# A change to a kernel

A Trainium2 kernel in Tile for eight cores. Each change is traced through the code before it is run; then its result is given, and at the end why.

## The inputs

From the reference program:

~~~python
kernel_name = 'mk_adj_preln_d1_adj_r2_6c73da'
_drawn_inputs = setup_float32
def setup_float32(seed: int=0):
    np.random.seed(seed)
    _w = jnp.asarray
    def _rec_inputs():
        import jax
        import jax.numpy as jnp
        _gk = jax.random.key(0)
        x = -0.0005207 + 1.001 * jax.random.normal(jax.random.fold_in(_gk, 1), (16, 512, 128), jnp.float32)
        _a = jax.random.bernoulli(jax.random.fold_in(_gk, 2), 0.03125, (16, 512, 512))
        _a = jnp.logical_or(_a, jnp.swapaxes(_a, -1, -2))
        _a = jnp.logical_or(_a, jnp.eye(512, dtype=bool))
        _af = _a.astype(jnp.float32)
        _af = _af * jax.random.uniform(jax.random.fold_in(_gk, 3), (16, 512, 512), jnp.float32, 0.05, 1)
        adj = _af
        return (x, adj)
    x, adj = _rec_inputs()
    def _L0_gnn_setup():
        import jax, jax.numpy as jnp
        import numpy as np
        B, N, F = (8, 512, 128)
        OUT, REL = (128, 16)
        NADJ = 7
        key = jax.random.key(0)
        k0, k1, k2, k3, k4 = jax.random.split(key, 5)
        features = jax.random.normal(k0, (B, N, F), dtype=jnp.float32)
        A1 = jax.random.uniform(k1, (B, N, N), dtype=jnp.float32)
        A2 = jax.random.uniform(k2, (B, N, N), dtype=jnp.float32)
        W = jax.random.normal(k3, (NADJ, F + REL, OUT), dtype=jnp.float32) * 0.05
        W_edges = jnp.ones((NADJ, REL), dtype=jnp.float32)
        b = jax.random.uniform(k4, (N, OUT), dtype=jnp.float32, minval=-0.05, maxval=0.05)
        return {'features': features, 'A1': A1, 'A2': A2, 'W': W, 'W_edges': W_edges, 'b': b}
    _L0_gnn_all = _L0_gnn_setup()
    _L0_gnn_in = {k: v for k, v in _L0_gnn_all.items() if k in ('W', 'W_edges', 'b')}
    del _L0_gnn_all
    return {'x': x, 'adj': adj, 'L0_gnn_W': _L0_gnn_in['W'], 'L0_gnn_W_edges': _L0_gnn_in['W_edges'], 'L0_gnn_b': _L0_gnn_in['b']}
def setup_float32(seed=0):
    import zlib
    import numpy as np
    out = dict(_drawn_inputs(seed))
    spreads = {'L0_gnn_W_edges': (1.0, 0.2)}
    factors = {'L0_gnn_b': 8.0}
    for name, (base, spread) in spreads.items():
        noise = np.random.default_rng([zlib.crc32(name.encode()), seed]).standard_normal(out[name].shape)
        drawn = base * np.exp(spread * noise) if base else spread * noise
        out[name] = jnp.asarray(drawn.astype(out[name].dtype))
    for name, factor in factors.items():
        out[name] = (out[name] * factor).astype(out[name].dtype)
    return out
def setup_inputs():
    return {k: jnp.asarray(v).astype(jnp.bfloat16) for k, v in setup_float32(0).items()}
~~~

## The kernel

This version passes the check below.

~~~python
import concourse.bass as bass
from concourse import mybir
from concourse.libnrt import (
    PhysicalAddress,
    get_dma_mask_from_physical,
    logical_to_physical_core_id,
)
F32 = mybir.dt.float32
BF = mybir.dt.bfloat16
ACT = mybir.ActivationFunctionType
ALU = mybir.AluOpType
ENG = mybir.EngineType
AX = mybir.AxisListType
CORES = ("core_b", "core_a", "hbm")
SLOT = [r & 1 | (r & 4) >> 1 | (r & 2) << 1 for r in range(8)]
ADJ = (0, 1, 3, 4)
EYE = (2, 5, 6)
def input_shard_spec():
    return {"x": (CORES, None, None), "adj": (CORES, None, None)}
def kernel(tc, ins, outs):
    nc = tc.nc
    x, adj, W, We, b = (ins[k] for k in ("x", "adj", "L0_gnn_W", "L0_gnn_W_edges", "L0_gnn_b"))
    out = outs[0]
    NB, N, F, R, T = 2, 512, 128, 7, 4
    from contextlib import ExitStack
    with ExitStack() as st:
        const = st.enter_context(tc.tile_pool(name="const", bufs=1))
        big = st.enter_context(tc.tile_pool(name="big", bufs=1))
        psM = st.enter_context(tc.tile_pool(name="psM", bufs=4, space=bass.MemoryType.PSUM))
        psO = st.enter_context(tc.tile_pool(name="psO", bufs=4, space=bass.MemoryType.PSUM))
        xs = big.tile([128, NB, T, F], BF, name="xs")
        A = [big.tile([128, T, N], BF, name=f"A{i}") for i in range(NB)]
        Wm = const.tile([128, R, 128], BF, name="Wm")
        Wr = const.tile([16, R, 128], BF, name="Wr")
        WeT = const.tile([16, R], BF, name="WeT")
        bs = const.tile([128, T, 128], BF, name="bs")
        warm = const.tile([128, 128], BF, name="warm")
        ident = const.tile([128, 128], BF, name="ident")
        ones = const.tile([128, 1], BF, name="ones")
        eps = const.tile([128, 1], F32, name="eps")
        rs = [const.tile([128, 4, 32], BF, name=f"rs{i}") for i in range(NB)]
        WeB = const.tile([16, 4, 128], BF, name="WeB")
        cz = const.tile([128, 512], BF, name="cz")
        ccol = const.tile([128, 3], F32, name="ccol")
        sts = const.tile([128, NB, T, 6], F32, name="sts")
        mv = const.tile([128, NB, T, 2], F32, name="mv")
        std = const.tile([128, NB, T], F32, name="std")
        rstd = const.tile([128, NB, T], F32, name="rstd")
        nmr = const.tile([128, NB, T], F32, name="nmr")
        xb = big.tile([128, NB, T, F], BF, name="xb")
        h = [big.tile([128, T, F], BF, name=f"h{i}") for i in range(NB)]
        hT = [big.tile([128, N], BF, name=f"hT{i}") for i in range(NB)]
        AT = [big.tile([128, T, T, 128], BF, name=f"AT{i}") for i in range(NB)]
        G1 = [big.tile([128, N], BF, name=f"G1{i}") for i in range(NB)]
        G2 = [big.tile([128, T, 128], BF, name=f"G2{i}") for i in range(NB)]
        rsT = [big.tile([128, 128], BF, name=f"rsT{i}") for i in range(NB)]
        er = [[big.tile([128, N], BF, name=f"er{i}{k}") for k in range(3)] for i in range(NB)]
        em = [[big.tile([128, N], BF, name=f"em{i}{k}") for k in range(2)] for i in range(NB)]
        ae = [big.tile([128, 4, 4, 128], BF, name=f"ae{i}") for i in range(NB)]
        ah = [big.tile([128, 2, 2, 128], BF, name=f"ah{i}") for i in range(NB)]
        hy = [big.tile([128, T, F], BF, name=f"hy{i}") for i in range(NB)]
        PIECES = [(i, q, 2) for i in range(NB) for q in (0, 2)]
        am = [big.tile([128, 2, F], BF, name=f"am{k}") for k in range(4)]
        om = [big.tile([128, 2, F], BF, name=f"om{k}") for k in range(4)]
        gath = [big.tile([128, 8, 2, F], BF, name=f"gath{k}") for k in range(4)]
        mine = [g[:, 0] for g in gath]
        cp = big.tile([128, 3, N], BF, name="cp")
        acc = const.tile([128, NB, 3], F32, name="acc")
        sp = [big.tile([128, 3, N], BF, name=f"sp{i}") for i in range(NB)]
        with tc.manual_schedule(engines={ENG.PE, ENG.DVE, ENG.Activation, ENG.Pool, ENG.SP}), ExitStack() as st2:
            def ld_x(eng, i):
                eng.dma_start(xs[:, i], x[i].rearrange("(p t) f -> p t f", t=T))
            def ld_a(eng, i, q):
                eng.dma_start(A[i][:, 2 * q : 2 * q + 2, :], adj[i].rearrange("(p t) m -> p t m", t=T)[:, 2 * q : 2 * q + 2, :])
            ld_x(nc.sync, 0)
            for t in range(T):
                nc.sync.dma_start(A[0][:, t, :], adj[0].rearrange("(p t) m -> p t m", t=T)[:, t, :])
            ld_x(nc.sync, 1)
            with nc.allow_non_contiguous_dma(reason="tiny"):
                nc.sync.dma_start(WeT[:], We.rearrange("r d -> d r"))
            nc.sync.dma_start(Wr[:], W[:, F : F + 16, :].rearrange("r d o -> d r o"))
            nc.sync.dma_start(Wm[:], W[:, 0:F, :].rearrange("r f o -> f r o"))
            ld_a(nc.sync, 1, 0)
            ld_a(nc.sync, 1, 1)
            nc.sync.dma_start(bs[:], b.rearrange("(p t) o -> p t o", t=T))
            nc.vector.memset(warm[:], 0.0)
            nc.vector.memset(eps[:], 1e-5)
            nc.gpsimd.memset(ident[:], 0.0)
            nc.gpsimd.affine_select(
                out=ident[:], in_=ident[:], compare_op=ALU.not_equal, fill=1.0, base=0,
                pattern=[[-1, 128]], channel_multiplier=1,
            )
            nc.gpsimd.memset(ones[:], 1.0)
            nc.gpsimd.memset(WeB[:], 0.0)
            for i in range(NB):
                nc.gpsimd.memset(rs[i][:], 0.0)
            ow = out.rearrange("(c i) (p t) o -> c i p t o", i=NB, t=T)
            cc = st2.enter_context(
                tc.collective(
                    replica_groups=[list(range(8))], shared_outs=[g[:, 1:] for g in gath], sems=2 * len(PIECES)
                )
            )
            def mtile(shape, dt, name):
                return psM.tile(shape, dt, name=name, tag="m")
            pw = mtile([128, N], F32, "pw")
            for _ in range(6):
                nc.tensor.matmul(
                    pw[:].rearrange("p (a c) -> p a c", a=4), lhsT=warm[:],
                    rhs=warm[:].unsqueeze(1).to_broadcast([128, 4, 128]), start=True, stop=True,
                )
            def bn(i, ts):
                for t in ts:
                    nc.vector.bn_stats(sts[:, i, t, :], xs[:, i, t, :])
            def aggr(i, ts):
                for t in ts:
                    nc.vector.bn_aggr(mv[:, i, t, :], sts[:, i, t, :])
            def sqrt(i, a, c):
                nc.scalar.activation(std[:, i, a:c], mv[:, i, a:c, 1], ACT.Sqrt, bias=eps[:], scale=1.0)
            def recip(i, a, c):
                nc.vector.reciprocal(rstd[:, i, a:c], std[:, i, a:c])
            def shift(i, a, c):
                nc.vector.scalar_tensor_tensor(nmr[:, i, a:c], mv[:, i, a:c, 0], -1.0, rstd[:, i, a:c], op0=ALU.mult, op1=ALU.mult)
            def norm(i, ts):
                for t in ts:
                    nc.scalar.activation(h[i][:, t, :], xs[:, i, t, :], ACT.Relu, bias=nmr[:, i, t : t + 1], scale=rstd[:, i, t : t + 1])
            P = {}
            def at_pe(i, q):
                if (i, q) != (1, 0):
                    pt = psO.tile([128, T, 2, 128], BF, name="pt", tag="o")
                else:
                    pt = mtile([128, T, 2, 128], BF, "pt")
                P["at", i, q] = pt
                for t in range(2):
                    for t1 in range(T):
                        nc.tensor.transpose(pt[:, t1, t, :], A[i][:, 2 * q + t, t1::4], ident[:])
            def at_ev(i, q):
                (nc.scalar.copy if (i, q) == (0, 0) else nc.vector.tensor_copy)(AT[i][:, :, 2 * q : 2 * q + 2, :], P["at", i, q][:])
            def rs2_pe(i):
                pr = P["rs", i]
                for t1 in range(T):
                    nc.tensor.matmul(pr[:, 1, t1 : t1 + 1], lhsT=sp[i][:, 2, t1::4], rhs=ones[:], start=True, stop=True)
            def asum(i):
                nc.gpsimd.tensor_tensor(sp[i][:, 0:2], A[i][:, 0:2, :], A[i][:, 2:4, :], op=ALU.add)
                nc.gpsimd.tensor_tensor(sp[i][:, 2], sp[i][:, 0], sp[i][:, 1], op=ALU.add)
            def rs1_dve(i, ts):
                for t in ts:
                    nc.vector.tensor_scalar(cp[:, t], A[i][:, t, :], 1.0, 0.0, op0=ALU.mult, op1=ALU.add, accum_out=acc[:, i, t : t + 1])
            def rs1_pe(i):
                P["rs", i] = pr = psO.tile([128, 2, 4], F32, name="pr", tag="o")
                for t in range(1 + 2 * i, T):
                    for t1 in range(T):
                        nc.tensor.matmul(pr[:, 0, t : t + 1], lhsT=AT[i][:, t1, t, :], rhs=ones[:], start=(t1 == 0), stop=(t1 == T - 1))
            def rs_ev(i):
                a = 1 + 2 * i
                nc.vector.tensor_copy(
                    rs[i][:, :, a:8], P["rs", i][:].rearrange("p d t -> p (d t)")[:, a:8].unsqueeze(1).to_broadcast([128, 4, 8 - a])
                )
            def rst_pe(i):
                P["rt", i] = pq = psO.tile([128, 128], BF, name="pq", tag="o")
                nc.tensor.transpose(pq[:], rs[i][:].rearrange("p g d -> p (g d)"), ident[:])
            def rst_ev(i):
                (nc.vector.tensor_copy, nc.scalar.copy)[i](rsT[i][:], P["rt", i][:])
            def ht_pe(i):
                P["ht", i] = ph = mtile([128, N], BF, "ph")
                for t in (0, 1, 3, 2):
                    nc.tensor.transpose(ph[:, t * 128 : (t + 1) * 128], h[i][:, t, :], ident[:])
            def ht_ev(i):
                nc.scalar.copy(hT[i][:], P["ht", i][:])
            def g2_pe(i, ts=range(T)):
                if 0 in ts:
                    P["g2", i] = mtile([128, N], F32, "pg2")
                pg = P["g2", i]
                for t in ts:
                    nc.tensor.matmul(pg[:], lhsT=h[i][:, t, :], rhs=A[i][:, t, :], start=(t == 0), stop=(t == T - 1))
            def g1_pe(i, a=0, c=T):
                P["g1", i, a] = pg = mtile([128, N], F32, "pg1")
                for t in range(T):
                    nc.tensor.matmul(pg[:, 0 : 128 * (c - a)], lhsT=h[i][:, t, :], rhs=AT[i][:, t, a:c].rearrange("j t p -> j (t p)"), start=(t == 0), stop=(t == T - 1))
            def g2_ev(i):
                nc.scalar.copy(G2[i][:], P["g2", i][:].rearrange("f (p t) -> f t p", t=T))
            def g1_ev(i, a=0, c=T, b=0):
                nc.scalar.copy(G1[i][:, 128 * a : 128 * c], P["g1", i, b][:, 128 * (a - b) : 128 * (c - b)])
            def eye_pe(i, k):
                P["e", i, k] = po = mtile([128, N], F32, "pe")
                nc.tensor.matmul(po[:], lhsT=Wm[:, EYE[k], :], rhs=hT[i][:], start=True, stop=True)
            def eye_ev(i, k):
                nc.scalar.activation(er[i][k][:], P["e", i, k][:], ACT.Identity, bias=ccol[:, k : k + 1], scale=1.0)
            def eye_max(i):
                nc.vector.tensor_tensor(em[i][0][:], er[i][0][:], er[i][1][:], op=ALU.max)
            def eye_last(i):
                nc.vector.tensor_tensor(em[i][1][:], em[i][0][:], er[i][2][:], op=ALU.max)
            def em_pe(i):
                if i == 0:
                    pf = psO.tile([128, T, 128], BF, name="pf", tag="o")
                else:
                    pf = mtile([128, T, 128], BF, "pf")
                P["em", i] = pf
                for t in range(T):
                    nc.tensor.transpose(pf[:, t, :], em[i][1][:, t * 128 : (t + 1) * 128], ident[:])
            def bias(i):
                for t in range(T):
                    P["o", i, t] = psO.tile([128, 4, 128], F32, name="po", tag="o")
                    if (i, t) == (0, 0):
                        adj_pe(0, 0)
                for t in range(T):
                    nc.tensor.matmul(
                        P["o", i, t][:].rearrange("p r o -> p (r o)"), lhsT=rsT[i][32 * t : 32 * t + 32, :],
                        rhs=cz[32 * t : 32 * t + 32, :], start=(i, t) != (0, 0), stop=(i, t) == (0, 0),
                    )
            def adj_pe(i, t, part=(0, 1)):
                po, first = P["o", i, t], (i, t) == (0, 0)
                if 0 in part:
                    nc.tensor.matmul(po[:, 2:4, :].rearrange("p r o -> p (r o)"), lhsT=G2[i][:, t, :], rhs=Wm[:, 3:5, :].rearrange("f r o -> f (r o)"), start=first, stop=False)
                if 1 in part:
                    nc.tensor.matmul(po[:, 0:2, :].rearrange("p r o -> p (r o)"), lhsT=G1[i][:, t * 128 : (t + 1) * 128], rhs=Wm[:, 0:2, :].rearrange("f r o -> f (r o)"), start=False, stop=not first)
            def adj_red(i, t):
                nc.vector.tensor_reduce(am[2 * i + t // 2][:, t % 2, :], P["o", i, t][:].rearrange("p r o -> p o r"), axis=AX.X, op=ALU.max)
            def adj_ev(i, t):
                nc.scalar.copy(ae[i][:, t], P["o", i, t][:])
            def adj_max1(i, t, step):
                if step == 0:
                    nc.vector.tensor_tensor(ah[i][:, t % 2], ae[i][:, t, 0:2, :], ae[i][:, t, 2:4, :], op=ALU.max)
                else:
                    nc.vector.tensor_tensor(am[2 * i + t // 2][:, t % 2, :], ah[i][:, t % 2, 0, :], ah[i][:, t % 2, 1, :], op=ALU.max)
            def fin_max(k, a=0, c=2):
                i, t0, n = PIECES[k]
                nc.vector.tensor_tensor(om[k][:, a:c], P["em", i][:, t0 + a : t0 + c, :], am[k][:, a:c], op=ALU.max)
            def fin_add(k, a=0, c=2):
                i, t0, n = PIECES[k]
                nc.vector.tensor_tensor(mine[k][:, a:c], om[k][:, a:c], xb[:, i, t0 + a : t0 + c, :], op=ALU.add)
            def hy_norm(i, ts):
                for t in ts:
                    nc.vector.tensor_scalar(hy[i][:, t, :], xs[:, i, t, :], mv[:, i, t, 0:1], rstd[:, i, t : t + 1], op0=ALU.subtract, op1=ALU.mult)
            def hy_relu(i, a, c):
                nc.vector.tensor_scalar(h[i][:, a:c, :], hy[i][:, a:c, :], 0.0, None, op0=ALU.max)
            bn(0, (0, 1))
            aggr(0, (0, 1))
            sqrt(0, 0, 2)
            bn(0, (2, 3))
            recip(0, 0, 2)
            aggr(0, (2, 3))
            sqrt(0, 2, 4)
            hy_norm(0, (0, 1))
            recip(0, 2, 4)
            hy_relu(0, 0, 2)
            shift(0, 2, 4)
            hy_norm(0, (3,))
            norm(0, (2,))
            at_pe(0, 0)
            hy_relu(0, 3, 4)
            at_ev(0, 0)
            at_pe(0, 1)
            at_ev(0, 1)
            for g, r in enumerate(ADJ):
                nc.gpsimd.tensor_copy(WeB[:, g, 4 * (g // 2) :: 33], WeT[:, r : r + 1].to_broadcast([16, 4]))
            asum(0)
            asum(1)
            nc.gpsimd.tensor_tensor(xb[:, 0], xs[:, 0], bs[:], op=ALU.add)
            g2_pe(0, (0, 1))
            pc = psO.tile([128, 3], F32, name="pc", tag="o")
            for k, r in enumerate(EYE):
                nc.tensor.matmul(pc[:, k : k + 1], lhsT=Wr[:, r, :], rhs=WeT[:, r : r + 1], start=True, stop=True)
            pz = psO.tile([128, 512], F32, name="pz", tag="o")
            for g, r in enumerate(ADJ):
                nc.tensor.matmul(pz[:, g * 128 : (g + 1) * 128], lhsT=WeB[:, g, :], rhs=Wr[:, r, :], start=True, stop=True)
            nc.scalar.copy(cz[:], pz[:])
            ht_pe(0)
            ht_ev(0)
            g2_pe(0, (2, 3))
            bn(1, range(T))
            aggr(1, range(T))
            rs1_dve(0, (0,))
            nc.vector.tensor_copy(ccol[:], pc[:])
            sqrt(1, 0, 4)
            g2_ev(0)
            recip(1, 0, 4)
            shift(1, 0, 4)
            g1_pe(0)
            g1_ev(0)
            norm(1, (0, 1, 2))
            rs1_pe(0)
            hy_norm(1, (3,))
            nc.vector.tensor_copy(rs[0][:, :, 0:1], acc[:, 0, 0:1].unsqueeze(1).to_broadcast([128, 4, 1]))
            hy_relu(1, 3, 4)
            rs1_dve(1, (0,))
            at_pe(1, 0)
            at_ev(1, 0)
            at_pe(1, 1)
            rs2_pe(0)
            rs_ev(0)
            at_ev(1, 1)
            eye_pe(0, 0)
            eye_ev(0, 0)
            eye_pe(0, 1)
            eye_ev(0, 1)
            rst_pe(0)
            rst_ev(0)
            rs1_dve(1, (1, 2))
            nc.gpsimd.tensor_copy(rs[1][:, :, 0:3], acc[:, 1].unsqueeze(1).to_broadcast([128, 4, 3]))
            nc.gpsimd.tensor_tensor(xb[:, 1], xs[:, 1], bs[:], op=ALU.add)
            ht_pe(1)
            ht_ev(1)
            eye_pe(0, 2)
            eye_ev(0, 2)
            bias(0)
            adj_pe(0, 1)
            adj_pe(0, 2)
            adj_pe(0, 3)
            eye_max(0)
            adj_red(0, 0)
            eye_pe(1, 0)
            adj_red(0, 1)
            adj_ev(0, 3)
            eye_ev(1, 0)
            eye_last(0)
            for k in (1, 2):
                eye_pe(1, k)
                eye_ev(1, k)
            rs1_pe(1)
            rs2_pe(1)
            g2_pe(1, (0,))
            em_pe(0)
            g2_pe(1, (1,))
            adj_red(0, 2)
            rs_ev(1)
            adj_max1(0, 3, 0)
            for t in range(2):
                fin_max(0, t, t + 1)
            adj_max1(0, 3, 1)
            for t in range(2):
                fin_add(0, t, t + 1)
            g2_pe(1, (2,))
            rst_pe(1)
            g2_pe(1, (3,))
            rst_ev(1)
            g2_ev(1)
            for t in range(2):
                fin_max(1, t, t + 1)
            eye_max(1)
            for t in range(2):
                fin_add(1, t, t + 1)
            eye_last(1)
            g1_pe(1, 0, 2)
            g1_ev(1, 0, 1)
            g1_ev(1, 1, 2)
            bias(1)
            adj_pe(1, 0)
            adj_pe(1, 1)
            g1_pe(1, 2, 4)
            em_pe(1)
            g1_ev(1, 2, 3, 2)
            g1_ev(1, 3, 4, 2)
            for part in range(2):
                for t in (2, 3):
                    adj_pe(1, t, (part,))
            adj_ev(1, 2)
            adj_red(1, 0)
            adj_red(1, 1)
            fin_max(2, 0, 1)
            fin_max(2, 1, 2)
            fin_add(2, 0, 1)
            fin_add(2, 1, 2)
            adj_red(1, 3)
            adj_max1(1, 2, 0)
            fin_max(3, 1, 2)
            adj_max1(1, 2, 1)
            fin_add(3, 1, 2)
            fin_max(3, 0, 1)
            fin_add(3, 0, 1)
            def sends(k, q):
                if k == 2 and SLOT[q] == 1:
                    return [slice(0, 2)]
                return [slice(t, t + 1) for t in ((1, 0) if k == 3 else (0, 1))]
            for arm in tc.SwitchCoreId([ENG.Pool, ENG.SP], n=512):
                rank = arm.logical % 8
                base = arm.logical - rank
                node = arm.node_id_4
                phys = [logical_to_physical_core_id(base + q, node, trn_type="TRN2") for q in range(8)]
                dst = PhysicalAddress.from_phys(phys[0], node_id=node)
                masks = [get_dma_mask_from_physical(p, phys[0]) for p in phys]
                bits = [bin(m).count("1") for m in masks]
                if rank == 0:
                    cc.wait_entry_barrier(synchronizes=[g[:, 1:] for g in gath])
                    order = [(k, a, c) for k in range(4) for a, c in ((0, 1), (1, 4), (4, 8))]
                    order.insert(8, order.pop(9))
                    order.insert(1, order.pop(3))
                    for k, a, c in order:
                        i, t0, n = PIECES[k]
                        if c > 1:
                            cc.wait_inc(
                                cc.sems[2 * k + a // 4], sum(bits[q] * len(sends(k, q)) for q in range(1, 8) if a <= SLOT[q] < c),
                                acquire=[gath[k][:, max(a, 1) : c]],
                            )
                        nc.sync.dma_start(
                            ow[a:c, i, :, t0 : t0 + n].rearrange("c p t o -> p c t o"), gath[k][:, a:c],
                        )
                else:
                    for k, (i, t0, n) in enumerate(PIECES):
                        for t in sends(k, rank):
                            cc.remote_dma(
                                gath[k][:, SLOT[rank], t], mine[k][:, t], remote_sem=cc.sems[2 * k + SLOT[rank] // 4],
                                pid=dst.pnc, routing_id=dst.rid, dma_engine_mask=masks[rank],
                            )
~~~

## The check

Each version is built for the chip and then run in the instruction-level simulator with its race detector on. The run must end, and the outputs must be finite and agree with the reference within bounds. A version can fail by a data race, a semaphore race, a deadlock, NaN or inf, wrong values, a read of memory that it has not written, or a refusal by the build. The simulator fills memory that was never written with NaN and refuses most reads of bytes that still belong to an earlier tile. Tile gives a tile its slot at its first write; tiles of one tag take their slots in the order in which the code first writes them, while other ready work may be reordered; a deadlock over slots is found when the kernel is built.

## Change 1, to the kernel above

~~~diff
--- before.py
+++ after.py
@@ -123,7 +123,7 @@
             def norm(i, ts):
                 for t in ts:
                     nc.scalar.activation(h[i][:, t, :], xs[:, i, t, :], ACT.Relu, bias=nmr[:, i, t : t + 1], scale=rstd[:, i, t : t + 1])
-            P = {}
+            P, H = {}, {}
             def at_pe(i, q):
                 if (i, q) != (1, 0):
                     pt = psO.tile([128, T, 2, 128], BF, name="pt", tag="o")
@@ -207,6 +207,37 @@
                         P["o", i, t][:].rearrange("p r o -> p (r o)"), lhsT=rsT[i][32 * t : 32 * t + 32, :],
                         rhs=cz[32 * t : 32 * t + 32, :], start=(i, t) != (0, 0), stop=(i, t) == (0, 0),
                     )
+            def bias1():
+                def mm(t, ap, c, start):
+                    nc.tensor.matmul(
+                        ap.rearrange("p r o -> p (r o)"), lhsT=rsT[1][32 * t : 32 * t + 32, :],
+                        rhs=cz[32 * t : 32 * t + 32, 128 * c : 128 * (c + ap.shape[1])], start=start, stop=False,
+                    )
+                po, x1, y1, x = (psO.tile([128, 4, 128], F32, name="po", tag="o") for _ in range(4))
+                y = mtile([128, 4, 128], F32, "py")
+                H["o", 0, 0], H["o", 0, 1] = po[:, 0:2], po[:, 2:4]
+                H["o", 1, 0], H["o", 1, 1] = y1[:, 0:2], x1[:, 0:2]
+                H["o", 2, 0], H["o", 2, 1] = y[:, 0:2], x[:, 0:2]
+                H["o", 3, 0], H["o", 3, 1] = y[:, 2:4], x[:, 2:4]
+                P["o", 1, 0] = po
+                mm(2, H["o", 2, 1], 2, True)
+                mm(3, H["o", 3, 0], 0, True)
+                mm(0, po[:], 0, True)
+                mm(1, H["o", 1, 1], 2, True)
+                mm(1, H["o", 1, 0], 0, True)
+                mm(3, H["o", 3, 1], 2, False)
+                mm(2, H["o", 2, 0], 0, False)
+            def adj1_pe(t, part):
+                r = (0, 3)[part]
+                lhsT = G1[1][:, t * 128 : (t + 1) * 128] if part == 0 else G2[1][:, t, :]
+                nc.tensor.matmul(
+                    H["o", t, part].rearrange("p r o -> p (r o)"), lhsT=lhsT,
+                    rhs=Wm[:, r : r + 2, :].rearrange("f r o -> f (r o)"), start=False, stop=part == 0 or t > 0,
+                )
+            def half_ev(t):
+                nc.scalar.copy(ae[1][:, t, 2:4], H["o", t, 1])
+            def half_max(t):
+                nc.vector.tensor_tensor(ah[1][:, t % 2], H["o", t, 0], ae[1][:, t, 2:4], op=ALU.max)
             def adj_pe(i, t, part=(0, 1)):
                 po, first = P["o", i, t], (i, t) == (0, 0)
                 if 0 in part:
@@ -343,34 +374,38 @@
             g1_pe(1, 0, 2)
             g1_ev(1, 0, 1)
             g1_ev(1, 1, 2)
-            bias(1)
-            adj_pe(1, 0)
-            adj_pe(1, 1)
+            bias1()
+            for t in range(2):
+                for part in (1, 0):
+                    adj1_pe(t, part)
+            half_ev(1)
             g1_pe(1, 2, 4)
             em_pe(1)
             g1_ev(1, 2, 3, 2)
             g1_ev(1, 3, 4, 2)
-            for part in range(2):
+            for part in (1, 0):
                 for t in (2, 3):
-                    adj_pe(1, t, (part,))
-            adj_ev(1, 2)
+                    adj1_pe(t, part)
+            half_ev(2)
+            half_ev(3)
             adj_red(1, 0)
-            adj_red(1, 1)
+            half_max(1)
             fin_max(2, 0, 1)
+            adj_max1(1, 1, 1)
+            fin_add(2, 0, 1)
             fin_max(2, 1, 2)
-            fin_add(2, 0, 1)
             fin_add(2, 1, 2)
-            adj_red(1, 3)
-            adj_max1(1, 2, 0)
-            fin_max(3, 1, 2)
+            half_max(2)
+            half_max(3)
             adj_max1(1, 2, 1)
-            fin_add(3, 1, 2)
-            fin_max(3, 0, 1)
-            fin_add(3, 0, 1)
+            adj_max1(1, 3, 1)
+            for f in (fin_max, fin_add):
+                for t in range(2):
+                    f(3, t, t + 1)
             def sends(k, q):
                 if k == 2 and SLOT[q] == 1:
                     return [slice(0, 2)]
-                return [slice(t, t + 1) for t in ((1, 0) if k == 3 else (0, 1))]
+                return [slice(t, t + 1) for t in range(2)]
             for arm in tc.SwitchCoreId([ENG.Pool, ENG.SP], n=512):
                 rank = arm.logical % 8
                 base = arm.logical - rank
~~~

### Trace

1. The diff, hunk by hunk.
   - `P, H = {}, {}`: a new dictionary for half-bank views.
   - `bias1`: four `psO` tiles (`po, x1, y1, x`, tag "o") and one `psM` tile (`y`, tag "m"), each one 2 KiB bank. Seven K=32 matmuls read `rsT[1]` and `cz`.
   - `adj1_pe`: K=128 matmuls into a half bank. `half_ev`: ACT copies a PSUM half to `ae[1][:, t, 2:4]`. `half_max`: DVE takes the max of a PSUM half and `ae`, into `ah[1][:, t % 2]`.
   - The tail calls for batch 1 are reordered, and `adj_red(1, 1)`, `adj_red(1, 3)` and `adj_ev(1, 2)` disappear.
   - `sends`: piece 3 now goes out in order t=0, t=1.

2. Names and shapes. `mm` uses `128 * (c + ap.shape[1])`. For `po[:]` that is `cz[0:32, 0:512]` against 4×128 columns. For a half with c=2 it is 256:512, and with c=0 it is 0:256. `cz` group g follows `ADJ = (0, 1, 3, 4)`. Part 0 therefore needs groups 0,1 with `Wm[:, 0:2]`, and part 1 groups 2,3 with `Wm[:, 3:5]`; `r = (0, 3)[part]` does this. The bias calls pair (2,1)→c=2, (3,0)→0, (1,1)→2, (1,0)→0, (3,1)→2, (2,0)→0: all agree. The local `x` shadows the input only inside `bias1`. `P["o", 1, t]` is now set for t=0 only, and its single remaining reader is `adj_red(1, 0)`.

3. Does a `start=True` wipe a neighbour's partial sum? The Trainium skill's PSUM page says such a matmul clears the written-bits of the whole bank on the quadrants it writes. All outputs here have M=128, so all four quadrants are covered.
   - Bank x: `mm(2, H["o", 2, 1], 2, True)` writes columns 0:256 and clears 256:512. Then `mm(3, H["o", 3, 1], 2, False)` finds clear bits in 256:512 and overwrites.
   - Bank y: `mm(3, H["o", 3, 0], 0, True)` writes 256:512, then `mm(2, H["o", 2, 0], 0, False)` overwrites 0:256.
   - `po`, `x1` and `y1` each have one start.
   
   No second start occurs in any of these banks. All `adj1_pe` calls use `start=False` and add onto set bits. `stop` has no effect on the bits. For t=0 the last matmul stops (part 0); for t=1..3 each half stops once. The unused upper halves of `x1` and `y1` are never read.

4. Two row tiles write one bank: x is written from rows 64–95 and later 96–127, and y the other way round. The same page warns that different row tiles may not access one bank at the same time. Number the matmuls 0..6: x(row tile 2), y(3), po(0), x1(1), y1(1), x(3), y(2).
   - Numbers 3 and 4 use the same row tile, so 4 streams only after 3 has streamed. The TensorE page says matmuls start and end in program order, so 0, 1 and 2 have ended by the time 3 ends.
   - Number 5 starts after 4 starts, so its write to x follows number 0's write.
   - Number 6 follows 5. Number 5 shares row tile 3 with number 1, so y's first write is over as well.
   
   Could drains overlap? Number 0 is 256 columns and was issued three matmuls before 3. Number 5 streams through the same depth after that, so its outputs come later. The following `adj1_pe` matmuls have K=128 and occupy all row tiles. What remains open is how strictly the race detector models this; the ordering itself holds.

5. Slots of tag "o". Before `bias1` the order of first writes ends with the four `po` of batch 0, `pr`(1), `pf`(0), `pq`(1). The new first-write order is x, po, x1, y1. The slots they need are freed by `adj_ev(0, 3)`/`adj_red(0, 2)`, `rs_ev(1)`, `fin_max(0..1)` (the last readers of `pf`) and `rst_ev(1)`. Each stands earlier in its engine's order and depends only on PE work issued before `bias1`. For instance `fin_max(1, 1, 2)` needs `adj_max1(0, 3, 1)`, fed by `adj_ev(0, 3)`. No cycle arises.

6. Slots of tag "m". The late order is eye(1,0), eye(1,1), eye(1,2), pg2(1), pg1(1,0), y, pg1(1,2), pf(1). With four slots, y waits for `eye_ev(1, 1)`, pg1(1,2) for `eye_ev(1, 2)`, and pf(1) for `g2_ev(1)`. All three are ACT work issued before `g1_ev(1, 0, 1)`. y stays live to the end, and pf(1) is the last tile of the tag, so nothing waits behind y. This closes.

7. ACT and PE order. `half_ev(1)` now precedes `g1_ev(1, 2, 3, 2)` on ACT. It needs `adj1_pe(1, 1)`, which needs only `G2[1]`, already evacuated by `g2_ev(1)`. `adj1_pe(0, 0)` and `adj1_pe(1, 0)` need `G1` columns 0:256, written by the two preceding `g1_ev`. PE then goes on to `g1_pe(1, 2, 4)`. In the t=2,3 loop part 1 (`G2`) runs first, then part 0 reads `G1` columns 256:512 after `g1_ev(1, 2, ...)` and `g1_ev(1, 3, ...)`. There is no circular wait.

8. Bank conflicts between engines. `half_ev(1)` reads x1 while PE may write y1: different banks. `half_ev(2)` reads x columns 0:256 and is traced after `adj1_pe(3, 1)`, the last write to x; Tile serializes same-bank accesses of two engines within a tensor, so it waits for that one. `half_max(2)` and `half_max(3)` read y on DVE after both part-0 matmuls, and ACT never reads y. `adj_red(1, 0)` alone reads `po`. No two engines meet in a bank.

9. Operand rules. `half_max` takes one PSUM input (`H["o", t, 0]`) and one SBUF input, within the one-PSUM-tensor limit. Both are [128, 2, 128], as is `ah[1][:, t % 2]`, and all start at partition 0. The fp32 and bf16 mix is converted on load, and bf16 rounding is monotone, so the max is unaffected in any material way.

10. Data flow of the tail.
    - t=1: `half_max(1)` writes `ah[1][:, 1]`, `adj_max1(1, 1, 1)` writes `am[2][:, 1]`, then `fin_max(2, 1, 2)` reads it. `am[2][:, 0]` comes from `adj_red(1, 0)` before `fin_max(2, 0, 1)`.
    - t=2: `ah[1][:, 0]` → `am[3][:, 0]`.
    - t=3: `half_max(3)` reuses `ah[1][:, 1]` after `adj_max1(1, 1, 1)` has read it, a hazard Tile tracks; it yields `am[3][:, 1]`.
    - The closing loop runs both `fin_max(3, ...)`, then both `fin_add(3, ...)`.
    
    Each max covers relations (0,3) and (1,4), then those two: all four. `ae[1][:, t, 2:4]` for t=1,2,3 is written by `half_ev(t)` before its only reader; the 0:2 halves are unread.

11. Sends. `len(sends(k, q))` stays 2 for k=3, and `(k, q)` with `SLOT[q] == 1`, k=2 is untouched. The wait totals and increments on `cc.sems` therefore agree, and no wait tests a partial count. Each send still follows the `fin_add` writing `mine[3][:, t]`, which precedes the switch.

12. Views held before allocation: `H` keeps slices of tiles taken before their first write. Tile addresses are symbolic until scheduling, so a slice carries the tile rather than an address. This closes.

13. Weighing: no failure was met. The riskiest new access is the pair of row-tile writes sharing banks x and y. It is closed by `mm(1, H["o", 1, 0], 0, True)`, which must wait behind its predecessor on the same row tile, and by the in-order ends. The `start=False` writes land on bits cleared earlier in the same bank. The forecast is that the version passes, with residual doubt about the detector's view of the row tiles.

Verdict before the run: it passes the check (chance of passing: 83 in 100).

### Result

The version failed with a data race.

~~~text
concourse.bass_interp.WorkerRaceCondition: Worker process crashed during simulation: 1 (exit code 1), 2 (exit code 1), 3 (exit code 1), 4 (exit code 1), 5 (exit code 1), 6 (exit code 1), 7 (exit code 1), 8 (exit code 1)
Worker 1 raised bass_rust.PsumBankConflict: PSUM bank conflict (core 0): PE WRITE(po_439) and the earlier PE WRITE(po_439) both use PSUM bank 7, partitions 0-31, and nothing orders them: the earlier instruction is PE instruction #236 and engine PE is only synchronized with PE instructions through #224. PSUM collision: two Tensor Engine matmuls from different row tiles (stationary operands at SBUF partitions 64 and 96, tiling mode 32x128) write the same PSUM bank quadrant (partitions 0-127 and 0-127) without ordering. The PE array runs different row tiles of one tiling mode concurrently; on trn [cut]
Prior Instruction I-441 :  PE Matmult out=[dt.float32@po_439_set:[[512, 128], [1, 256]]] in=[dt.bfloat16@cz_120_set+33024:[[512, 32], [1, 256]], dt.bfloat16@rsT1_139_set+8192:[[128, 32], [1, 128]]] start_tensor_calc=True stop_tensor_calc=False tile_size=(32, 128) tile_position=(64, 0) ldweights=False  layer=timed_kernel
Current Instruction I-446 :  PE Matmult out=[dt.float32@po_439_set+256:[[512, 128], [1, 256]]] in=[dt.bfloat16@cz_120_set+49408:[[512, 32], [1, 256]], dt.bfloat16@rsT1_139_set+12288:[[128, 32], [1, 128]]] start_tensor_calc=False stop_tensor_calc=False tile_size=(32, 128) tile_position=(96, 0) ldweights=False  layer=timed_kernel
Prior Instruction Traceback:
File "kernel.py", line 377, in kernel
bias1()
File "kernel.py", line 223, in bias1
mm(2, H["o", 2, 1], 2, True)
File "kernel.py", line 212, in mm
nc.tensor.matmul(
~~~

## Trying a fix

The message names two PE writes to one `po` tile in bank 7. I-441, PE #236, is `mm(2, H["o", 2, 1], 2, True)`: row tile 64, columns 0:256 of `x`. I-446 writes `+256` from row tile 96, which is `mm(3, H["o", 3, 1], 2, False)`. PE is synchronized only through #224. Step 4 relied on queue order, but different row tiles of one tiling mode run concurrently and may not write one bank quadrant unordered; the message is cut there. The fault came with `H["o", 3, 1] = x[:, 2:4]`'s assignment. The assignment of `y` has the same slip, row tile 96 then 64. Each bias bank needs one row tile. Giving t=1 one bank and adding one `psM` tile keeps the separate halves for t=2 and t=3.

~~~diff
--- before.py
+++ after.py
@@ -214,18 +214,17 @@
                         rhs=cz[32 * t : 32 * t + 32, 128 * c : 128 * (c + ap.shape[1])], start=start, stop=False,
                     )
-                po, x1, y1, x = (psO.tile([128, 4, 128], F32, name="po", tag="o") for _ in range(4))
-                y = mtile([128, 4, 128], F32, "py")
+                po, x1, x, z = (psO.tile([128, 4, 128], F32, name="po", tag="o") for _ in range(4))
+                y, w = (mtile([128, 4, 128], F32, "py") for _ in range(2))
                 H["o", 0, 0], H["o", 0, 1] = po[:, 0:2], po[:, 2:4]
-                H["o", 1, 0], H["o", 1, 1] = y1[:, 0:2], x1[:, 0:2]
+                H["o", 1, 0], H["o", 1, 1] = x1[:, 0:2], x1[:, 2:4]
                 H["o", 2, 0], H["o", 2, 1] = y[:, 0:2], x[:, 0:2]
-                H["o", 3, 0], H["o", 3, 1] = y[:, 2:4], x[:, 2:4]
+                H["o", 3, 0], H["o", 3, 1] = w[:, 0:2], z[:, 0:2]
                 P["o", 1, 0] = po
                 mm(2, H["o", 2, 1], 2, True)
                 mm(3, H["o", 3, 0], 0, True)
                 mm(0, po[:], 0, True)
-                mm(1, H["o", 1, 1], 2, True)
-                mm(1, H["o", 1, 0], 0, True)
-                mm(3, H["o", 3, 1], 2, False)
-                mm(2, H["o", 2, 0], 0, False)
+                mm(1, x1[:], 0, True)
+                mm(3, H["o", 3, 1], 2, True)
+                mm(2, H["o", 2, 0], 0, True)
             def adj1_pe(t, part):
                 r = (0, 3)[part]
@@ -233,5 +232,5 @@
                 nc.tensor.matmul(
                     H["o", t, part].rearrange("p r o -> p (r o)"), lhsT=lhsT,
-                    rhs=Wm[:, r : r + 2, :].rearrange("f r o -> f (r o)"), start=False, stop=part == 0 or t > 0,
+                    rhs=Wm[:, r : r + 2, :].rearrange("f r o -> f (r o)"), start=False, stop=part == 0 or t > 1,
                 )
             def half_ev(t):
~~~

Each of the six bias banks now has one row tile and one start, so no cross-row-tile pair remains. The risk is slots: tag "m" gains a tile. The two new tiles follow `eye_ev(1, 1)` and `eye_ev(1, 2)`, `pg1` follows `g2_ev(1)`, and `pf` follows `g1_ev(1, 1, 2)`, all issued before `half_ev(1)` on ACT. Tag "o" keeps four tiles. No cycle appears; a hidden second fault is the remaining doubt. Chance of passing: 88 in 100.

The patched version passed the check.

The pass confirms that the detector accepts one row tile per bias bank, `y` included; it was not run on a chip. The patch cures the fault without a wait between row tiles, though it moves other waits: `pg1(1, 2)` and `pf(1)` wait for slots of tag "m" that are freed one tile later. It gives up t=1's two banks, so `half_ev(1)` now shares `x1` with `adj1_pe(1, 0)` and waits for it. The change of `t > 0` to `t > 1` was not tested alone. The forecast's "two new tiles", `y` and `w`, are new against the kernel before change 1; against the failing version only `w` is new in tag "m".

## Why change 1 failed

The deciding rule is in the Trainium skill's PSUM page: different row tiles of one tiling mode may not write one PSUM bank and quadrant at the same time, and software must order them. Before the change, `bias(i)` gave each t its own `P["o", i, t]`, and so each bank one row tile.

On a chip the page measured error 1004 for such pairs at four or more columns. Whether four matmuls between them leave an overlap is unmeasured.

The trace in hindsight. Step 4 went wrong. It saw both row-tile pairs and cited the warning, then closed on "the ordering itself holds". It took matmuls ending in program order, plus the row tile shared by numbers 3 and 4, as an order of number 5 behind number 0, and argued alike for bank `y`.

Queue order serves a pair on the same row tile; across row tiles no semaphore or wait in `bias1` supplied the ordering that software owes. Step 13 repeated the false closure and let the open question about the detector count only as residual doubt.

The printed code showed the danger in advance: `bias(i)` has a separate tile for each `t`, and `bias1` dropped that for t=2 and t=3. Step 3 is right about the written-bits, but they do not bear on concurrency. The slot orders of steps 5 and 6 recount correctly. The patched version adds one tile to tag "m" and still builds and passes.

To carry over. When matmuls on row tiles (here K=32) are repacked so that several outputs share a PSUM bank, list the row tile (start partition of `lhsT`) and the tiling mode of every write to each bank; two different row tiles of one tiling mode that write the same bank quadrant need an explicit ordering or separate banks, and program order on PE does not close it.
